# A change to a kernel

A Trainium2 kernel in raw Bass for eight cores. Each change is traced through the code before it is run; then its result is given, and at the end why.

## The inputs

From the reference program:

~~~python
kernel_name = 'mk_seq_postln_d1_jaxref_1024_1f0ce2'
~~~

The reference program's inputs, by name, type and shape, before any split over the cores:

~~~text
L0_attn_x: float32 [4, 4096, 1024]
L0_attn_W_in: float32 [1024, 1024]
L0_attn_b_in: float32 [1024]
L0_attn_B_mat: float32 [1024, 16]
L0_attn_C_mat: float32 [16, 1024]
L0_attn_W_B: float32 [1024, 1024]
L0_attn_b_B: float32 [1024]
L0_attn_W_D: float32 [1024, 1024]
L0_attn_b_D: float32 [1024]
L0_attn_W_out: float32 [1024, 1024]
L0_attn_b_out: float32 [1024]
L0_attn_W_ig: float32 [1024, 16]
L0_attn_b_ig: float32 [16]
L0_attn_W_fg: float32 [1024, 16]
L0_attn_b_fg: float32 [16]
L0_attn_gamma: float32 [1024]
L0_attn_beta: float32 [1024]
L0_ffn_w1: float32 [4096, 1024]
L0_ffn_conv_w: float32 [4096, 1, 3]
L0_ffn_conv_b: float32 [4096]
L0_ffn_w2: float32 [1024, 4096]
~~~

## The kernel

This version passes the check below. Parts that the changes do not touch are left out, as marked.

~~~python
import contextlib
import numpy as np
import ml_dtypes
import concourse.bass as bass
import concourse.mybir as mybir
from concourse.bass_utils import run_bass_kernel_spmd
F32 = mybir.dt.float32
BF16 = mybir.dt.bfloat16
I16 = mybir.dt.int16
F8 = mybir.dt.float8e4
AF = mybir.ActivationFunctionType
OP = mybir.AluOpType
AX = mybir.AxisListType.X
B, T, H, S, DH = 4, 4096, 1024, 16, 4096
EXT = T // 2 + 4
EXTP = 2176
EPS = 1e-5
NT = (EXT + 127) // 128
GM = 80
AW = 256
AWM = EXT - 7 * AW
NAG = 8
SW = 4 * AWM
RS = 5
NU = 32
NPRE = 8
GW = 256
NG = (T // 2) // GW
HW = GW + 2
NP = 16
RING = 48
MXP = 4
DQP = 10
QUANT_AT = {5: 0, 6: 1, 8: 2, 9: 3, 11: 4, 12: 5, 14: 6, 15: 7}
NSTEP = NP * (NG + 2) + 3
RQW = 384
def agroup(g):
    g0 = g * AW
    g1 = EXT if g == NAG - 1 else g0 + AW
    return g0, g1 - g0
def tile_group(t):
    g = min(t // 2, NAG - 1)
    return g, t - 2 * g
def tile_rows(t):
    return min(EXT, (t + 1) * 128) - t * 128
def group_tiles(g):
    return range(2 * g, 2 * g + 2) if g < NAG - 1 else range(2 * g, NT)
def tern_at(slot):
    k = slot - 16
    if 0 <= k < 2 * NU:
        return "t1", 1 + k // NU, k % NU
    p, m = divmod(slot - T2_SLOT, 8)
    k = 6 * p + m - 1
    if p >= 0 and 1 <= m <= 6 and k < 2 * NU:
        return "t2", 1 + k // NU, k % NU
    return None
T2_SLOT = 24 + 2 * NU
FIN_SLOT = 16 + 2 * NU
def build_stream():
    s = [("xo", 0, 0), ("xo", 0, 1)]
    s += [("w", 0, c) for c in range(8)]
    s += [("bt", 0, c) for c in range(8)] + [("it", 0, c) for c in range(8)]
    s += [("xq", i, h) for i in range(NPRE) for h in range(2)]
    s += [("w", 1, c) for c in range(8)]
    for slot in range(8, 24 * NAG):
        g, r = divmod(slot, 24)
        if r in (10, 12) and g + 1 < NAG:
            s.append(("xo", g + 1, (r - 10) // 2))
        if slot < 16:
            s.append(("w", 2, slot - 8))
        if tern_at(slot):
            s.append(tern_at(slot))
    return s
STREAM = build_stream()
PLACE = {item: i for i, item in enumerate(STREAM)}
def unit_block(w, i):
    return ((i // 4) * 128, (i % 4) * 1024) if w == 1 else (i * 128, 0)
TILE_SLOTS = {0: 0, 9: 1}
def tile_piece(slot, off):
    g, r = divmod(slot, 24)
    if g < NAG:
        for first, si in TILE_SLOTS.items():
            if r - off == first and g >= 1:
                return 2 * (g - 1) + si
        return None
    v = slot - 24 * NAG - off
    return 2 * (NAG - 1) + v // 9 if v >= 0 and v % 9 == 0 and v // 9 < 3 else None
NSLOT = 24 * NAG
LADDER_STEPS = 30
def build_nc():
    nc = bass.Bass("TRN2", target_bir_lowering=False)
    def din(name, shape, dt=F32):
        return nc.dram_tensor(name, shape, dt, kind="ExternalInput").ap()
    x_tm = din("x_tm", [EXT, H])
    xo_fm = din("xo_fm", [NAG * 2 * 128, SW])
    xq_fm = din("xq_fm", [NPRE * 2 * 128, SW])
    W_in = din("W_in", [H, H])
    W_D = din("W_D", [H, H])
    W_out = din("W_out", [H, H])
    W_in_T = din("W_in_T", [H, H])
    W_B_T = din("W_B_T", [H, H])
    B_cols = din("B_cols", [128, 8 * S])
    ig_cols = din("ig_cols", [128, 8 * S])
    fg_cols = din("fg_cols", [128, 8 * S])
    C_ext = din("C_ext", [81, H])
    b_in_cols = din("b_in_cols", [128, 8])
    b_B_cols = din("b_B_cols", [128, 8])
    b_out_cols = din("b_out_cols", [128, 8])
    b_gate = din("b_gate", [GM, 1])
    gamma_b = din("gamma_b", [128, H])
    beta_b = din("beta_b", [128, H])
    convw = din("convw", [128, 3 * 32])
    convb = din("convb", [128, 32])
    w1t_f = din("w1t_f", [H, DH])
    w2t_f = din("w2t_f", [DH, H])
    qmask = din("qmask", [128, NT])
    hsel = din("hsel", [GM, 1])
    id_f32 = din("id_f32", [128, 128])
    hs_init = din("hs_init", [81, AWM], BF16)
    out_tm = nc.dram_tensor("out_tm", [T // 2, H], F32, kind="ExternalOutput").ap()
    w1q_hbm = nc.dram_tensor("w1q_hbm", [H, DH], F8, kind="Internal").ap()
    w2q_hbm = nc.dram_tensor("w2q_hbm", [DH, H], F8, kind="Internal").ap()
    r1_hbm = nc.dram_tensor("r1_hbm", [EXT, H], F32, kind="Internal").ap()
    r1q_hbm = nc.dram_tensor("r1q_hbm", [EXTP, H], BF16, kind="Internal").ap()
    root = contextlib.ExitStack()
    st_b = contextlib.ExitStack()
    st_c = contextlib.ExitStack()
    def psum(stack, name, shape):
        return stack.enter_context(nc.psum_tensor(name, shape, F32))
    def sem(name):
        return root.enter_context(nc.semaphore(name))
    SIZES = {"small": 3616, "win": 32768, "wdx": 32768 + 16640, "wout": 32768,
# ... lines 133 to 138 left out
    def at(reg, name, shape, dt=F32):
        size = 4 if dt == F32 else 1 if dt == F8 else 2
        for n in shape[1:]:
            size *= n
        t = nc.alloc_sbuf_tensor_at(name, shape, dt, offset=fill[reg])
        fill[reg] += (size + 31) // 32 * 32
        assert fill[reg] <= start[reg] + SIZES[reg], (name, reg)
        return t
    s_idf = at("small", "s_idf", [128, 128])
    s_mean = at("small", "s_mean", [128, 2])
    dqcols = at("small", "dqcols", [128, NT])
    s_convw = at("small", "s_convw", [128, 3 * 32])
    s_convb = at("small", "s_convb", [128, 32])
# ... lines 152 to 154 left out
    tcl = [at("small", f"tcl{i}", [128, 12]) for i in range(2)]
    s_qmask = at("small", "s_qmask", [128, NT])
    s_qm127 = at("small", "s_qm127", [128, NT])
    s_hsel = at("small", "s_hsel", [GM, 1])
    s_ones = at("small", "s_ones", [128, 128])
# ... lines 160 to 183 left out
    CA = at("mid", "CA", [81, H], BF16)
# ... lines 185 to 259 left out
    tr_pe = sem("tr_pe")
    lad_v = sem("lad_v")
    lad_a = sem("lad_a")
    lad_g = sem("lad_g")
# ... lines 264 to 298 left out
    NEARLY, NMID, NLATE = 4, 12, 2
    LV, LA, LG = 11, 3, 12
    OC = 7
    def wait_loaded(eng, *item):
        i = PLACE[item]
        eng.wait_ge(st_ld[i % RS], 16 * (i // RS + 1))
    def wait_used(eng, *item):
        i = PLACE[item]
        eng.wait_ge(st_free[i % RS], i // RS + 1)
    def buf(*item):
        return stream[PLACE[item] % RS]
    def freed(*item):
        return st_free[PLACE[item] % RS]
    def wait_slot(eng, n):
        if n < 4:
            return
        g, r = divmod(n - 4, 24)
        ph, m = divmod(r, 8)
        eng.wait_ge((xp_ev, y_ev, z_ev)[ph], g * 8 + m + 1)
    def wait_stream_done(eng):
        for item in STREAM[-RS:]:
            wait_used(eng, *item)
    def wait_attention(eng, ph):
        eng.wait_ge(attn_mm, 24 * (NAG - 1) + 8 * (ph + 1))
    def wait_ladder(eng):
        eng.wait_ge(lad_v, LV * NT)
        eng.wait_ge(lad_a, LA * NT)
        eng.wait_ge(lad_g, LG * NT)
        eng.wait_ge(r1_st, 16 * NT)
        eng.wait_ge(r1q_st, 16 * (NT + 1))
    def x_index(kind, g, h):
        if kind == "xq":
            return 2 + 2 * g + h
        return h if g == 0 else 16 + 2 * g + h
    def gate_item(kind, g):
        if kind == "xq":
            return 1 + g, (1 + g) % 2, 1 + g % 2
        return (0, 0, 0) if g == 0 else (NPRE + g, 0, g % 2)
    def scan_index(kind, g):
        return g if kind == "xq" else NPRE + g
    def sp_tern_store(sp, w, i):
        k = (w - 1) * NU + i
        r0, c0 = unit_block(w, i)
        sp.wait_ge(t2_cast, k + 1)
        sp.dma_start(out=(w1q_hbm, w2q_hbm)[w - 1][r0:r0 + 128, c0:c0 + 1024],
                     in_=tb[k % 4][:]).then_inc(tb_st[k % 4], 16)
    def sp_consts_mid(sp):
        for dst, src in ((s_idf, id_f32), (s_hsel, hsel), (s_qmask, qmask), (bbc, b_B_cols),
                         (bgate, b_gate), (s_boutc, b_out_cols), (hsA[0], hs_init),
                         (hsA[1], hs_init), (s_convw, convw), (s_convb, convb)):
            sp.dma_start(out=dst[:], in_=src[:]).then_inc(c_mid, 16)
        sp.dma_start(out=xtm[0:81, :], in_=C_ext[:]).then_inc(c_mid, 16)
        sp.dma_start(out=CA[0:1, 0:AWM], in_=hs_init[1:2, :]).then_inc(c_mid, 16)
    def sp_consts_late(sp):
        sp.dma_start(out=s_gamb[:], in_=gamma_b[:]).then_inc(c_late, 16)
        sp.dma_start(out=s_betb[:], in_=beta_b[:]).then_inc(c_late, 16)
# ... lines 355 to 378 left out
    def sp_group_r1q(sp, g):
        a0 = g * GW
        if g >= 2:
            sp.wait_ge(m1_mm, NP * (g - 1))
        sp.wait_ge(r1q_st, 16 * (2 * g + 4))
        for c in range(8):
            sp.dma_start(out=r1qg[g % 2][:, c * RQW:(c + 1) * RQW],
                         in_=r1q_hbm[a0:a0 + RQW, c * 128:(c + 1) * 128],
                         transpose=True).then_inc(r1t_ld[g % 2], 16)
    def sp_stage_c(sp):
# ... lines 389 to 402 left out
        for qd in range(4):
            d = w2q[:, qd * 8 * H:(qd + 1) * 8 * H].rearrange("p (c t) -> p c t", c=8)
            sp.dma_start(out=d, in_=w2q_hbm[qd * 1024:(qd + 1) * 1024, :].rearrange(
                "(c p) t -> p c t", p=128)).then_inc(w2_ld, 16)
        for L in range(1, NG + 2):
            g2 = L - 2
            if g2 == 0:
                wait_ladder(sp)
            for tn in (2 * g2, 2 * g2 + 1) if g2 >= 0 else ():
                if tn >= 2:
                    sp.wait_ge(out_st[tn % 2], 16 * (tn // 2))
                sp.dma_start(out=o_t[tn % 2][:], in_=r1_hbm[tn * 128 + 2:tn * 128 + 130, :]
                             ).then_inc(r1g_ld[tn % 2], 16)
            if L + 1 < NG:
                sp_group_r1q(sp, L + 1)
            for tn in (2 * g2, 2 * g2 + 1) if g2 >= 0 else ():
                sp.wait_ge(o_nrm, tn + 1)
                sp.dma_start(out=out_tm[tn * 128:(tn + 1) * 128, :], in_=o_t[tn % 2][:]
                             ).then_inc(out_st[tn % 2], 16)
        for i in range(2):
            sp.wait_ge(out_st[i], 16 * NG)
    def pe_fold_b(pe, c):
        wait_loaded(pe, "bt", 0, c)
        for nh in range(2):
            mm = pe.matmul(ps_tr[0:S, nh * 512:(nh + 1) * 512], bmt[:, c * S:(c + 1) * S],
                           buf("bt", 0, c)[:, nh * 512:(nh + 1) * 512],
                           start=(c == 0), stop=(c == 7))
        mm.then_inc(freed("bt", 0, c), 1)
# ... lines 431 to 485 left out
    def pe_transposes(pe, t):
        g, si = tile_group(t)
        uw = tile_rows(t)
        pe.wait_ge(z_ev, 8 * (g + 1))
        if t >= 1:
            pe.wait_ge(lad_v, LV * (t - 1) + 4)
        for m in range(8):
            c0 = m * AWM + si * 128
            tr = pe.transpose(ps_tr[0:uw, m * 128:(m + 1) * 128],
                              zS[g % 2][:, c0:c0 + uw], s_idf[:])
        tr.then_inc(tr_pe, 1)
    def pe_chunk(pe, slot):
        g, r = divmod(slot, 24)
        ph, m = divmod(r, 8)
        g0, w = agroup(g)
        od = ps_a[:, (slot % 4) * 512:(slot % 4) * 512 + w]
# ... lines 502 to 504 left out
            wc = k * H + m * 128
            if m == 0:
                if g == 0:
                    wait_used(pe, "w", ph, k)
                if ph == 0 and k % 4 == 0:
                    pe.wait_ge(x_hi, x_index("xo", g, k // 4) + 1)
                    wait_used(pe, "xo", g, k // 4)
                elif ph > 0:
                    pe.wait_ge((xp_lo, y_lo)[ph - 1], g * 8 + k + 1)
            mh = src_h[:, k * AWM:k * AWM + w]
            ml = src_l[:, k * AWM:k * AWM + w]
            pe.matmul(od, W_hi[ph][:, wc:wc + 128], mh, start=(k == 0), stop=False)
            pe.matmul(od, W_hi[ph][:, wc:wc + 128], ml, start=False, stop=False)
            mm = pe.matmul(od, W_lo[ph][:, wc:wc + 128], mh,
                           start=False, stop=(k == 7 and ph != 1))
        if ph == 1:
            if m == 0:
                pe.wait_ge(hs_lo, g + 1)
                pe.wait_ge(ca_hi, 4)
            mm = pe.matmul(od, CA[:, m * 128:(m + 1) * 128], hsA[g % 2][:, 0:w],
                           start=False, stop=True)
        mm.then_inc(attn_mm, 1)
    def pe_stage_b(pe):
        pe_chunk(pe, 0)
        pe.wait_ge(c_early, 16 * NEARLY)
        for c in range(8):
            pe_fold_b(pe, c)
            if c in (1, 3, 5):
                pe_chunk(pe, (c + 1) // 2)
        pe.nop().then_inc(gt_mm, 1)
        pe_chunk(pe, 4)
        pe.wait_ge(c_mid, 16 * NMID)
        pe_fold_rest(pe)
        pe_gates(pe, "xo", 0)
        for i in range(NPRE):
            pe_gates(pe, "xq", i)
        for slot in range(8, NSLOT):
            pe_chunk(pe, slot)
            if tile_piece(slot, 0) is not None:
                pe_transposes(pe, tile_piece(slot, 0))
            g, r = divmod(slot, 24)
            if r == 20 and g + 1 < NAG:
                pe_gates(pe, "xo", g + 1)
            if slot == FIN_SLOT:
                pe.wait_ge(fin_v, 1)
                pe.matmul(ps_g[1][:, 0:2], s_ones[:], tsum[:], start=True, stop=True
                          ).then_inc(fin_mm, 1)
    def pe_m2(pe, g, j):
        si, r = divmod(j, 64)
        nh, c = divmod(r, 32)
        tn = 2 * g + si
        if j < 32 and c % 4 == 0:
            pe.wait_ge(q_cast, 8 * g + c // 4 + 1)
            if g == 0:
                pe.wait_ge(w2_ld, 16 * 4)
        if c == 0 and tn >= 1:
            pe.wait_ge(o_ev, 2 * (tn - 1) + nh + 1)
        mm = pe.matmul(ps_o[:, nh * 512:(nh + 1) * 512],
                       hq_b[g % 2][:, c * GW + si * 128:c * GW + si * 128 + 128],
                       w2q[:, c * H + nh * 512:c * H + nh * 512 + 512],
                       start=(c == 0), stop=(c == 31))
        if c == 31:
            mm.then_inc(m2_mm, 1)
    def pe_m1(pe, L, p):
        n = NP * L + p
        if n >= 2:
            pe.wait_ge(h_ev, n - 1)
        if p == 0:
            pe.wait_ge(r1t_ld[L % 2], 128 * (L // 2 + 1))
        if L == 0 and p % 4 == 0:
            pe.wait_ge(w1_ld[p // 4], 16)
        for i in range(2):
            m = 2 * p + i
            for c in range(8):
                mm = pe.matmul(ps_m1[n % 2][:, i * 512:i * 512 + HW],
                               w1q[:, c * DH + m * 128:c * DH + m * 128 + 128],
                               r1qg[L % 2][:, c * RQW + 1:c * RQW + 1 + HW],
                               start=(c == 0), stop=(c == 7))
        mm.then_inc(m1_mm, 1)
    def pe_dq(pe, g):
        pe.wait_ge(lad_g, LG * (2 * g + 3))
        if g >= 2:
            pe.wait_ge(mx_v, 3 * (g - 2) + 1)
        for t, c0, c1 in ((2 * g, 1, 128), (2 * g + 1, 0, 128), (2 * g + 2, 0, 3)):
            o = (t - 2 * g) * 128 + c0 - 1
            mm = pe.matmul(ps_t[:, o:o + c1 - c0],
                           dqcols[:, t:t + 1].to_broadcast([128, 128]), s_idf[:, c0:c1],
                           start=True, stop=True)
        mm.then_inc(dq_mm, 1)
    def pe_stage_c(pe):
        pe.wait_ge(z_ev, 8 * NAG)
        pe.wait_ge(gate_sg, 2 * (NPRE + NAG))
        pe.wait_ge(gate_u, NPRE + NAG)
        pe.wait_ge(fin_v, 2)
        pe_dq(pe, 0)
        for i in range(NP * (NG + 2)):
            L, p = divmod(i, NP)
            q, g2 = L - 1, L - 2
            if tile_piece(NSLOT + i, 0) is not None:
                pe_transposes(pe, tile_piece(NSLOT + i, 0))
            if i == 2 * NP:
                pe.wait_ge(lad_v, LV * NT)
            if g2 >= 0:
                for j in range(8 * p, 8 * p + 8):
                    pe_m2(pe, g2, j)
            if p == MXP + 1 and 0 <= q < NG:
                pe.wait_ge(mx_v, 3 * q + 2)
                if q >= 1:
                    pe.wait_ge(q_v, 8 * q)
                for si in range(2):
                    mm = pe.matmul(ps_s[:, si * 128:(si + 1) * 128],
                                   acol[q % 2][:, 4 + si:5 + si].to_broadcast([128, 128]),
                                   s_idf[:], start=True, stop=True)
                mm.then_inc(s2_bc, 1)
            if L < NG:
                pe_m1(pe, L, p)
            if p == DQP and L + 1 < NG:
                pe_dq(pe, L + 1)
            if p == MXP and 0 <= q < NG:
                pe.wait_ge(h_max, (NP + 1) * (q + 1))
                pe.wait_ge(dq_cp, min(L, NG - 1) + 1)
                for si in range(2):
                    tr = pe.transpose(ps_t[:, si * 128:(si + 1) * 128],
                                      rmax[:, si * 128:(si + 1) * 128], s_idf[:])
                tr.then_inc(mx_tr, 1)
    def dve_lo_stream(v, kind, g, h):
        slot = g % 2 if kind == "xo" else (g + 1) % 2
        s_ = slice(h * SW, (h + 1) * SW)
        v.wait_ge(x_hi, x_index(kind, g, h) + 1)
        v.tensor_sub(X_lo[slot][:, s_], buf(kind, g, h)[:], X_hi[slot][:, s_]
                     ).then_inc(freed(kind, g, h), 1)
    def dve_lo_weight(v, wi, c):
        s_ = slice(c * H, (c + 1) * H)
        v.wait_ge(w_hi, wi * 8 + c + 1)
        v.tensor_sub(W_lo[wi][:, s_], buf("w", wi, c)[:, 0:H], W_hi[wi][:, s_]
                     ).then_inc(freed("w", wi, c), 1)
    def dve_u(v, kind, g):
        n, bank, st = gate_item(kind, g)
        w = agroup(g)[1] if kind == "xo" else AW
        u = gs[st][64:80, AWM:AWM + w]
        v.wait_ge(gate_sg, 2 * n + 2)
        if kind == "xq" and g >= 2:
            v.wait_ge(scan_v, scan_index("xq", g - 2) + 1)
        if kind == "xo" and g >= 1:
            v.wait_ge(scan_v, scan_index("xo", g - 1) + 1)
        v.scalar_tensor_tensor(u, ps_g[bank][0:S, 0:w], bG[0:S, :], gs[st][32:48, 0:w],
                               OP.add, OP.mult).then_inc(gate_u, 1)
    def dve_scan(v, kind, g):
        n, bank, st = gate_item(kind, g)
        k = scan_index(kind, g)
        w = agroup(g)[1] if kind == "xo" else AW
        if kind == "xq" and g == 0:
            init = 0.0
        elif kind == "xo" and g == 0:
            init = hs0[:]
        else:
            pst = 1 + (g - 1) % 2 if kind == "xq" else gate_item("xo", g - 1)[2]
            pw = AW
            init = gs[pst][0:S, pw - 1:pw]
            v.wait_ge(scan_v, k)
        v.wait_ge(gate_u, n + 1)
        if kind == "xo" and g >= 2:
            v.wait_ge(hs_lo, g - 1)
        v.tensor_tensor_scan(gs[st][0:S, 0:w], gs[st][64:80, 0:w],
                             gs[st][64:80, AWM:AWM + w], init, OP.mult, OP.add
                             ).then_inc(scan_v, 1)
    def dve_hs_lo(v, g):
        w = agroup(g)[1]
        v.wait_ge(hs_hi, 2 * g + 2)
        v.tensor_sub(hsA[g % 2][32:48, 0:w], gs[g % 2][0:S, 0:w], hsA[g % 2][0:S, 0:w]
                     ).then_inc(hs_lo, 1)
    def dve_start(v):
        v.memset(s_ones[:], 1.0).then_inc(setup_v, 1)
        v.memset(dqcols[:], 0.0).then_inc(setup_v, 1)
        v.memset(s_mhalf[:], -0.5).then_inc(setup_v, 1)
        v.memset(ab[:, 0:8 * GM], 0.0).then_inc(setup_v, 1)
        v.memset(q_b[:], 0.0).then_inc(pad_v, 1)
        for h in range(2):
            dve_lo_stream(v, "xo", 0, h)
        for c in range(8):
            dve_lo_weight(v, 0, c)
        v.wait_ge(c_mid, 16 * NMID)
        v.tensor_scalar(s_qm127[:], s_qmask[:], 127.0, None, OP.mult).then_inc(setup_v, 1)
        v.wait_ge(setup_v, 5)
        v.wait_ge(c_early, 16 * NEARLY)
        v.wait_ge(ca_hi, 3)
        v.tensor_sub(CA[64:81, :], xtm[64:81, :], t_s[64:81, :].bitcast(BF16)[:, 0:H]
                     ).then_inc(ca_hi, 1)
        Gv = ab[:, 0:8 * GM].rearrange("p (c t) -> p c t", c=8)
        v.tensor_copy(Gv[:, :, 32:48], wigt[:].rearrange("p (c t) -> p c t", c=8)
                      ).then_inc(g_fill, 1)
        v.tensor_copy(Gv[:, :, 64:80], wfgt[:].rearrange("p (c t) -> p c t", c=8)
                      ).then_inc(g_fill, 1)
        for slot in range(5):
            dve_slot(v, slot)
        v.wait_ge(gt_tr, 1)
        v.tensor_copy(Gv[:, :, 0:16], ps_g[0][:, 0:8 * S].rearrange("p (c t) -> p c t", c=8)
                      ).then_inc(g_fill, 1)
        dve_slot(v, 5)
# ... lines 704 to 738 left out
    def dve_tile(v, slot):
        t = tile_piece(slot, 1)
        if t is not None:
            e, b = tile_rows(t), LV * t
            v.wait_ge(tr_pe, t + 1)
            if t >= 1:
                v.wait_ge(lad_g, LG * t)
            for h in range(2):
                v.bn_stats(bst[0][0:e, h * 6:(h + 1) * 6], ps_tr[0:e, h * 512:(h + 1) * 512]
                           ).then_inc(lad_v, 1)
            v.wait_ge(lad_v, b + 2)
            v.bn_aggr(mv[0][0:e, :], bst[0][0:e, :].rearrange("p (c s) -> p c s", c=2)
                      ).then_inc(lad_v, 1)
        t = tile_piece(slot, 2)
        if t is not None:
            e, b = tile_rows(t), LV * t
            v.wait_ge(lad_v, b + 3)
            if t >= 1:
                v.wait_ge(lad_a, LA * (t - 1) + 2)
            v.scalar_tensor_tensor(t_s[0:e, :], ps_tr[0:e, :], mv[0][0:e, 0:1],
                                   s_gamb[0:e, :], OP.subtract, OP.mult).then_inc(lad_v, 1)
        t = tile_piece(slot, 3)
        if t is not None:
            e, b = tile_rows(t), LV * t
            v.wait_ge(lad_v, b + 4)
            v.wait_ge(lad_g, LG * t + 3)
            v.scalar_tensor_tensor(t_s[0:e, :], t_s[0:e, :], lc[0:e, 1:2], xtm[0:e, :],
                                   OP.mult, OP.add).then_inc(lad_v, 1)
        t = tile_piece(slot, 4)
        if t is not None:
            e, b = tile_rows(t), LV * t
            v.wait_ge(lad_v, b + 5)
            for h in range(2):
                v.bn_stats(bst[1][0:e, h * 6:(h + 1) * 6], t_s[0:e, h * 512:(h + 1) * 512]
                           ).then_inc(lad_v, 1)
            v.wait_ge(lad_v, b + 7)
            v.bn_aggr(mv[1][0:e, :], bst[1][0:e, :].rearrange("p (c s) -> p c s", c=2)
                      ).then_inc(lad_v, 1)
        t = tile_piece(slot, 7)
        if t is not None:
            e = tile_rows(t)
            v.wait_ge(lad_a, LA * t + 1)
            v.tensor_reduce(lc[0:e, 6:7], ab[0:e, :], AX, OP.max).then_inc(lad_v, 1)
        t = tile_piece(slot, 8)
        if t is not None:
            e = tile_rows(t)
            v.wait_ge(lad_g, LG * t + 9)
            v.reciprocal(lc[0:e, 9:10], lc[0:e, 8:9]).then_inc(lad_v, 1)
        t = tile_piece(slot, 9)
        if t is not None:
# ... lines 789 to 792 left out
            v.tensor_scalar(q_i[0:e, :], t_s[0:e, :], mv[1][0:e, 0:1], lc[0:e, 11:12],
                            OP.subtract, OP.mult).then_inc(lad_v, 1)
    def dve_unit(v, slot):
        u = tern_at(slot - 1)
        if u and u[0] == "t2":
            k = (u[1] - 1) * NU + u[2]
            v.wait_ge(t2_sc, k + 1)
            if k >= 2:
                v.wait_ge(t2_cast, k - 1)
            v.tensor_scalar(tk[k % 2][:], buf(*u)[:, 0:1024], 1.49, -1.49, OP.min, OP.max
                            ).then_inc(freed(*u), 1)
    def dve_beside(v, slot):
        g, r = divmod(slot, 24)
        if r in (11, 13) and g + 1 < NAG:
            dve_lo_stream(v, "xo", g + 1, (r - 11) // 2)
# ... lines 808 to 826 left out
    def dve_slot(v, slot):
        g, r = divmod(slot, 24)
        ph, m = divmod(r, 8)
        g0, w = agroup(g)
        s_ = slice(m * AWM, m * AWM + w)
# ... lines 832 to 859 left out
    def dve_stage_b(v):
        dve_start(v)
        v.wait_ge(c_late, 16 * NLATE)
        for slot in range(8, NSLOT):
            dve_slot(v, slot)
    def dve_conv(v, n):
        p = n % NP
        for i in range(2):
            m = 2 * p + i
            k = 2 * n + i
            h = hpre[n % 2][:, i * HW:(i + 1) * HW]
            sa = sc_a[n % 2][:, i * GW:(i + 1) * GW]
            v.wait_ge(conv_a, k + 1)
            v.scalar_tensor_tensor(sa, h[:, 0:GW], s_cw[:, m:m + 1], sa, OP.mult, OP.add
                                   ).then_inc(conv_c, 1)
        for i in range(2):
            m = 2 * p + i
            k = 2 * n + i
            h = hpre[n % 2][:, i * HW:(i + 1) * HW]
            sa = sc_a[n % 2][:, i * GW:(i + 1) * GW]
            v.wait_ge(conv_c, k + 1)
            v.scalar_tensor_tensor(sa, h[:, 2:2 + GW], s_cw[:, 64 + m:65 + m], sa, OP.mult,
                                   OP.add).then_inc(conv_d, 1)
    def dve_evict(v, L, p):
        n = NP * L + p
        v.wait_ge(m1_mm, n + 1)
        if p == 0:
            v.wait_ge(dq_cp, L + 1)
        if n >= 2:
            v.wait_ge(conv_a, 2 * (n - 1))
            v.wait_ge(conv_d, 2 * (n - 1))
        v.scalar_tensor_tensor(
            hpre[n % 2][:].rearrange("p (c t) -> p c t", c=2),
            ps_m1[n % 2][:].rearrange("p (c t) -> p c t", c=2)[:, :, 0:HW], 1.0,
            dqs[L % 2][:, None, :].to_broadcast([128, 2, HW]),
            OP.mult, OP.mult).then_inc(h_ev, 1)
    def dve_mx(v, q):
        ac = acol[q % 2]
        v.wait_ge(mx_tr, q + 1)
        v.tensor_reduce(ac[:, 0:2], ps_t[:, 0:GW].rearrange("p (c t) -> p c t", c=2),
                        AX, OP.max).then_inc(mx_v, 1)
        v.wait_ge(mx_v, 3 * q + 1)
        v.reciprocal(ac[:, 2:4], ac[:, 0:2]).then_inc(cw_v, 1)
        v.wait_ge(cw_v, 2 + q)
        v.tensor_scalar(ac[:, 4:6], ac[:, 2:4], 127.0, None, OP.mult).then_inc(mx_v, 1)
        v.tensor_scalar(ac[:, 6:8], ac[:, 0:2], s_mean[:, 1:2], 1.0 / 127.0, OP.mult,
                        OP.mult).then_inc(mx_v, 1)
    def dve_quant(v, q, j):
        J = 8 * q + j
        c0 = (J % 12) * 1024
        if j == 0:
            v.wait_ge(s2_bc, q + 1)
        if J >= 2:
            v.wait_ge(q_cast, J - 1)
        v.wait_ge(conv_s, NP * q + 2 * j + 2)
        v.scalar_tensor_tensor(
            hq_i[J % 2][:].rearrange("p (c t) -> p c t", c=4),
            hact[:, c0:c0 + 1024].rearrange("p (c t) -> p c t", c=4), 1.0,
            ps_s[:, None, 0:GW].to_broadcast([128, 4, GW]),
            OP.mult, OP.mult).then_inc(q_v, 1)
    def dve_max(v, L, p):
        n = NP * L + p
        v.wait_ge(h_abs, n + 1)
        c = (NP + 1) * L + p
        if p == 0:
            if L >= 1:
                v.wait_ge(h_max, c)
            v.tensor_scalar(rmax2[:], habs[n % 2][:], 1e-5, None, OP.max
                            ).then_inc(h_max, 1)
        else:
            v.wait_ge(h_max, c)
            v.tensor_tensor(rmax2[:], rmax2[:], habs[n % 2][:], op=OP.max
                            ).then_inc(h_max, 1)
        if p == NP - 1:
            v.wait_ge(h_max, c + 1)
            if L >= 1:
                v.wait_ge(mx_tr, L)
            v.tensor_tensor(rmax[:], rmax2[:, 0:GW], rmax2[:, GW:2 * GW], op=OP.max
                            ).then_inc(h_max, 1)
    def dve_o_half(v, tn, nh):
        g, si = divmod(tn, 2)
        s_ = slice(nh * 512, (nh + 1) * 512)
        v.wait_ge(m2_mm, 2 * tn + nh + 1)
        if nh == 0:
            v.wait_ge(r1g_ld[tn % 2], 16 * (tn // 2 + 1))
            if tn >= 2:
                v.wait_ge(o_nrm, tn - 1)
        v.scalar_tensor_tensor(o_t[tn % 2][:, s_], ps_o[:, s_], acol[g % 2][:, 6 + si:7 + si],
                               o_t[tn % 2][:, s_], OP.mult, OP.add,
                               accum_out=tcl[tn % 2][:, nh:nh + 1]).then_inc(o_ev, 1)
    def dve_stage_c(v):
        wait_stream_done(v)
        wait_attention(v, 2)
        v.wait_ge(t2_cast, 2 * NU)
        for i in range(4):
            v.wait_ge(tb_st[i], 16 * 2 * NU // 4)
        v.tensor_scalar(s_cw[:, 0:96], s_convw[:, 0:96], s_mean[:, 0:1], None, OP.mult
                        ).then_inc(cw_v, 1)
        v.wait_ge(cw_v, 1)
        for i in range(NSTEP):
            L, p = divmod(i, NP)
            q = L - 1
            if p == MXP + 1 and 0 <= q < NG:
                dve_mx(v, q)
            if p in QUANT_AT and 0 <= q < NG:
                dve_quant(v, q, QUANT_AT[p])
            if i < NP * NG:
                dve_evict(v, L, p)
            if 1 <= i <= NP * NG:
                dve_conv(v, i - 1)
            if 2 <= i <= NP * NG + 1:
                dve_max(v, *divmod(i - 2, NP))
            k = (i - 4) // 4 - 2 * NP // 4
            if i % 4 == 0 and 0 <= k < 4 * NG:
                dve_o_half(v, k // 2, k % 2)
            if i < LADDER_STEPS:
                dve_tile(v, NSLOT + i)
    def act_hi_stream(a, kind, g, h):
        slot = g % 2 if kind == "xo" else (g + 1) % 2
        s_ = slice(h * SW, (h + 1) * SW)
        wait_loaded(a, kind, g, h)
        if kind == "xq" and g == 1:
            a.wait_ge(attn_mm, 8)
            a.wait_ge(gate_mm, 1)
        elif kind == "xq" and g >= 2:
            a.wait_ge(gate_mm, gate_item("xq", g - 2)[0] + 1)
        elif kind == "xo" and g == 1:
            a.wait_ge(gate_mm, gate_item("xq", 6)[0] + 1)
        elif kind == "xo" and g >= 2:
            a.wait_ge(attn_mm, 24 * (g - 1))
        a.activation(X_hi[slot][:, s_], buf(kind, g, h)[:], AF.Copy).then_inc(x_hi, 1)
    def act_hi_weight(a, wi, c):
        wait_loaded(a, "w", wi, c)
        a.activation(W_hi[wi][:, c * H:(c + 1) * H], buf("w", wi, c)[:, 0:H], AF.Copy
                     ).then_inc(w_hi, 1)
    def act_gates(a, kind, g):
        n, bank, st = gate_item(kind, g)
        w = agroup(g)[1] if kind == "xo" else AW
        a.wait_ge(gate_mm, n + 1)
        if kind == "xq" and g >= 2:
            a.wait_ge(scan_v, scan_index("xq", g - 2) + 1)
        if kind == "xo" and g >= 1:
            a.wait_ge(scan_v, scan_index("xo", g - 1))
        for r in (slice(32, 48), slice(64, 80)):
            a.activation(gs[st][r, 0:w], ps_g[bank][r, 0:w], AF.Sigmoid, bias=bG[r, :]
                         ).then_inc(gate_sg, 1)
    def act_hs_hi(a, g):
        w = agroup(g)[1]
        a.wait_ge(scan_v, scan_index("xo", g) + 1)
        if g >= 2:
            a.wait_ge(attn_mm, 24 * (g - 2) + 16)
        for r in (0, 64):
            a.activation(hsA[g % 2][r:r + S, 0:w], gs[g % 2][0:S, 0:w], AF.Copy
                         ).then_inc(hs_hi, 1)
    def act_xtm_load(a, t):
        if t >= 1:
            a.wait_ge(lad_v, LV * (t - 1) + 5)
        else:
            a.wait_ge(ca_hi, 4)
        e = tile_rows(t)
        a.dma_start(out=xtm[0:e, :], in_=x_tm[t * 128:t * 128 + e, :]).then_inc(xtm_ld, 16)
    def act_start(a):
        for dst, src in ((s_binc, b_in_cols), (bmt, B_cols), (wigt, ig_cols), (wfgt, fg_cols)):
            a.dma_start(out=dst[:], in_=src[:]).then_inc(c_early, 16)
        act_hi_stream(a, "xo", 0, 0)
        act_hi_stream(a, "xo", 0, 1)
        for c in range(8):
            act_hi_weight(a, 0, c)
        a.wait_ge(c_mid, 16 * NMID)
        a.activation(CA[0:32, :], xtm[0:32, :], AF.Copy).then_inc(ca_hi, 1)
        a.activation(CA[32:64, :], xtm[32:64, :], AF.Copy).then_inc(ca_hi, 1)
        a.activation(t_s[64:81, :].bitcast(BF16)[:, 0:H], xtm[64:81, :], AF.Copy
                     ).then_inc(ca_hi, 1)
        for slot in range(4):
            act_slot(a, slot)
        a.wait_ge(gt_mm, 1)
        wait_used(a, "bt", 0, 7)
        a.wait_ge(ca_hi, 4)
        a.activation(t_s[0:S, :], ps_tr[0:S, :], AF.Copy).then_inc(gt_ev, 1)
        for slot in range(4, 8):
            act_slot(a, slot)
        wait_used(a, "it", 0, 7)
        a.wait_ge(gt_tr, 1)
        a.activation(t_s[0:GM, :], ps_tr[0:GM, :], AF.Copy).then_inc(wgt_ev, 1)
        a.wait_ge(wgt_tr, 1)
        a.activation(WG_hi[:].rearrange("p (c t) -> p c t", c=2),
                     ps_tr[:].rearrange("p (c t) -> p c t", c=2)[:, :, 0:4 * GM], AF.Copy
                     ).then_inc(wg_hi, 1)
        for i in range(NPRE):
            act_hi_stream(a, "xq", i, 0)
            act_hi_stream(a, "xq", i, 1)
            if i == 0:
                act_gates(a, "xo", 0)
            else:
                act_gates(a, "xq", i - 1)
        act_gates(a, "xq", NPRE - 1)
        for c in range(8):
            if c == 4:
                act_hs_hi(a, 0)
            act_hi_weight(a, 1, c)
    def act_tile(a, slot):
        t = tile_piece(slot, 4)
        if t is not None and t + 1 < NT:
            act_xtm_load(a, t + 1)
        t = tile_piece(slot, 6)
        if t is not None:
            e = tile_rows(t)
            a.wait_ge(lad_g, LG * t + 6)
# ... lines 1068 to 1072 left out
        if t is not None:
            e = tile_rows(t)
            a.wait_ge(lad_v, LV * t + 9)
            a.wait_ge(lad_g, LG * t + 7)
            a.activation(ab[0:e, :], t_s[0:e, :], AF.Identity, bias=lc[0:e, 5:6],
# ... lines 1078 to 1082 left out
        if t is not None:
            e = tile_rows(t)
            a.wait_ge(lad_v, LV * t + 11)
            a.wait_ge(r1q_st, 16 * (t + 1))
            a.activation(q_b[0:e, :], q_i[0:e, :], AF.Copy).then_inc(lad_a, 1)
# ... lines 1088 to 1090 left out
    def act_beside(a, slot):
        g, r = divmod(slot, 24)
        if r in (10, 12) and g + 1 < NAG:
            act_hi_stream(a, "xo", g + 1, (r - 10) // 2)
# ... lines 1095 to 1105 left out
            wait_loaded(a, *u)
            d = buf(*u)[:, 0:1024]
            if u[0] == "t1":
                a.activation(d, d, AF.Abs, accum_out=tacc[:, k:k + 1]).then_inc(freed(*u), 1)
            else:
                if k == 0:
                    a.wait_ge(fin_v, 3)
                a.activation(d, d, AF.Identity, scale=trec[:, u[1] - 1:u[1]]
                             ).then_inc(t2_sc, 1)
        act_tile(a, slot)
    def act_slot(a, slot):
        g, r = divmod(slot, 24)
        ph, m = divmod(r, 8)
        g0, w = agroup(g)
        s_ = slice(m * AWM, m * AWM + w)
        c = g * 8 + m
        if ph == 0:
            a.wait_ge(xp_ev, c + 1)
            a.activation(pB_h[:, s_], zS[g % 2][:, s_], AF.Copy).then_inc(xp_hi, 1)
        elif ph == 1:
            od = ps_a[:, (slot % 4) * 512:(slot % 4) * 512 + w]
            a.wait_ge(attn_mm, slot + 1)
            if c >= 2:
                a.wait_ge(y_lo, c - 1)
            a.activation(yf[m % 2][:, 0:w], od, AF.Tanh).then_inc(y_ev, 1)
            a.wait_ge(y_ev, c + 1)
            a.activation(X_hi[g % 2][:, s_], yf[m % 2][:, 0:w], AF.Copy).then_inc(y_hi, 1)
        act_beside(a, slot)
    def act_stage_b(a):
        act_start(a)
        a.wait_ge(pad_v, 1)
        a.dma_start(out=r1q_hbm[EXT:EXTP, :], in_=q_b[0:EXTP - EXT, :]
                    ).then_inc(r1q_st, 16)
        for slot in range(8, NSLOT):
            act_slot(a, slot)
    def act_tap(a, n):
        p = n % NP
        a.wait_ge(h_ev, n + 1)
        if n >= 2:
            a.wait_ge(conv_s, n - 1)
        for i in range(2):
            m = 2 * p + i
            a.activation(sc_a[n % 2][:, i * GW:(i + 1) * GW],
                         hpre[n % 2][:, i * HW + 1:i * HW + 1 + GW], AF.Identity,
                         bias=s_convb[:, m:m + 1], scale=s_cw[:, 32 + m:33 + m]
                         ).then_inc(conv_a, 1)
    def act_silu(a, n):
        c0 = (n % (RING // 2)) * 2 * GW
        a.wait_ge(conv_d, 2 * n + 2)
        if n >= RING // 2:
            a.wait_ge(q_v, (n - RING // 2) // 2 + 1)
            a.wait_ge(h_abs, n - RING // 2 + 1)
        a.activation(hact[:, c0:c0 + 2 * GW], sc_a[n % 2][:], AF.Silu).then_inc(conv_s, 1)
        a.wait_ge(conv_s, n + 1)
        if n >= 2:
            a.wait_ge(h_max, (NP + 1) * ((n - 2) // NP) + (n - 2) % NP + 1)
        a.activation(habs[n % 2][:], hact[:, c0:c0 + 2 * GW], AF.Abs).then_inc(h_abs, 1)
    def act_cast(a, q, j):
        J = 8 * q + j
        a.wait_ge(q_v, J + 1)
        if q >= 2 and j == 0:
            a.wait_ge(m2_mm, 4 * (q - 1))
        a.activation(hq_b[q % 2][:, j * 1024:(j + 1) * 1024], hq_i[J % 2][:], AF.Copy
                     ).then_inc(q_cast, 1)
    def act_o_square(a, tn):
        a.wait_ge(o_ev, 2 * tn + 2)
        if tn >= 1:
            a.wait_ge(o_sq, tn)
        a.activation(sq_t[:], o_t[tn % 2][:], AF.Square, accum_out=tcl[tn % 2][:, 2:3]
                     ).then_inc(o_sq, 1)
    def act_o_norm(a, tn):
        a.wait_ge(o_col, OC * (tn + 1))
        a.activation(o_t[tn % 2][:], o_t[tn % 2][:], AF.Identity, bias=tcl[tn % 2][:, 9:10],
                     scale=tcl[tn % 2][:, 8:9]).then_inc(o_nrm, 1)
    def act_dq(a, g):
        a.wait_ge(dq_mm, g + 1)
        if g >= 2:
            a.wait_ge(h_ev, NP * (g - 1))
        a.activation(dqs[g % 2][:], ps_t[:, 0:HW], AF.Copy).then_inc(dq_cp, 1)
    def act_stage_c(a):
        wait_stream_done(a)
        wait_attention(a, 2)
        a.wait_ge(t2_cast, 2 * NU)
        a.wait_ge(cw_v, 1)
        for i in range(NSTEP):
            L, p = divmod(i, NP)
            q = L - 1
            if i == 0:
                act_dq(a, 0)
            if i < NP * NG:
                act_tap(a, i)
            if 1 <= i <= NP * NG:
                act_silu(a, i - 1)
            if p in QUANT_AT and 0 <= q < NG:
                act_cast(a, q, QUANT_AT[p])
            tn = (i - 9) // 8 - 2 * NP // 8
            if i % 8 == 1 and 0 <= tn < 2 * NG:
                act_o_square(a, tn)
            tn = (i - 10) // 8 - 2 * NP // 8
            if i % 8 == 2 and 0 <= tn < 2 * NG:
                act_o_norm(a, tn)
            if p == DQP + 1 and L + 1 < NG:
                act_dq(a, L + 1)
            if i < LADDER_STEPS:
                act_tile(a, NSLOT + i)
            if i == LADDER_STEPS:
                wait_ladder(a)
    def pool_lo_stream(gp, kind, g, h):
        slot = g % 2 if kind == "xo" else (g + 1) % 2
        s_ = slice(h * SW, (h + 1) * SW)
        gp.wait_ge(x_hi, x_index(kind, g, h) + 1)
        gp.tensor_sub(X_lo[slot][:, s_], buf(kind, g, h)[:], X_hi[slot][:, s_]
                      ).then_inc(freed(kind, g, h), 1)
    def pool_tile(gp, slot):
        t = tile_piece(slot, 0)
        if t is not None:
            e = tile_rows(t)
            gp.wait_ge(xtm_ld, 16 * (t + 1))
            gp.tensor_tensor(xtm[0:e, :], xtm[0:e, :], s_betb[0:e, :], op=OP.add
                             ).then_inc(lad_g, 1)
        t = tile_piece(slot, 2)
        if t is not None:
            e, b = tile_rows(t), LG * t
            gp.wait_ge(lad_v, LV * t + 3)
            gp.tensor_scalar(lc[0:e, 0:1], mv[0][0:e, 1:2], EPS, None, OP.add
                             ).then_inc(lad_g, 1)
            gp.wait_ge(lad_g, b + 2)
            gp.tensor_tensor(lc[0:e, 1:2], lc[0:e, 0:1], s_mhalf[0:e, :], op=OP.pow
                             ).then_inc(lad_g, 1)
        t = tile_piece(slot, 5)
        if t is not None:
            e, b = tile_rows(t), LG * t
            gp.wait_ge(lad_v, LV * t + 8)
            gp.tensor_scalar(lc[0:e, 2:3], mv[1][0:e, 1:2], EPS, None, OP.add
                             ).then_inc(lad_g, 1)
            gp.wait_ge(lad_g, b + 4)
            gp.tensor_tensor(lc[0:e, 3:4], lc[0:e, 2:3], s_mhalf[0:e, :], op=OP.pow
                             ).then_inc(lad_g, 1)
            gp.tensor_scalar(lc[0:e, 4:5], mv[1][0:e, 0:1], -1.0, None, OP.mult
                             ).then_inc(lad_g, 1)
            gp.wait_ge(lad_g, b + 6)
            gp.tensor_tensor(lc[0:e, 5:6], lc[0:e, 4:5], lc[0:e, 3:4], op=OP.mult
                             ).then_inc(lad_g, 1)
        t = tile_piece(slot, 7)
        if t is not None:
            e, b = tile_rows(t), LG * t
            gp.wait_ge(lad_v, LV * t + 9)
            gp.tensor_tensor(lc[0:e, 7:8], lc[0:e, 6:7], lc[0:e, 3:4], op=OP.mult
                             ).then_inc(lad_g, 1)
            gp.wait_ge(lad_g, b + 8)
            gp.tensor_scalar(lc[0:e, 8:9], lc[0:e, 7:8], 1e-5, None, OP.max
                             ).then_inc(lad_g, 1)
            gp.wait_ge(lad_g, b + 9)
            gp.tensor_scalar(dqcols[0:e, t:t + 1], lc[0:e, 8:9], 1.0 / 127.0, None, OP.mult
                             ).then_inc(lad_g, 1)
        t = tile_piece(slot, 8)
        if t is not None:
            e, b = tile_rows(t), LG * t
            gp.wait_ge(lad_v, LV * t + 10)
            gp.tensor_tensor(lc[0:e, 10:11], lc[0:e, 9:10], lc[0:e, 3:4], op=OP.mult
                             ).then_inc(lad_g, 1)
            gp.wait_ge(lad_g, b + 11)
            gp.tensor_tensor(lc[0:e, 11:12], lc[0:e, 10:11], s_qm127[0:e, t:t + 1],
                             op=OP.mult).then_inc(lad_g, 1)
    def pool_stage_b(gp):
        for i in range(NPRE):
            pool_lo_stream(gp, "xq", i, 1)
        gp.wait_ge(setup_v, 5)
        gp.wait_ge(c_late, 16 * NLATE)
        for slot in range(8, NSLOT + LADDER_STEPS):
            pool_tile(gp, slot)
            u = tern_at(slot - 1)
            if u and u[0] == "t2":
                k = (u[1] - 1) * NU + u[2]
                wait_used(gp, *u)
                if k >= 4:
                    gp.wait_ge(tb_st[k % 4], 16 * (k // 4))
                gp.tensor_copy(tb[k % 4][:], tk[k % 2][:], saturate=False
                               ).then_inc(t2_cast, 1)
    def pool_stage_c(gp):
        for tn in range(2 * NG):
            c, b = tcl[tn % 2], OC * tn
            gp.wait_ge(o_ev, 2 * tn + 2)
            if tn >= 2:
                gp.wait_ge(o_nrm, tn - 1)
            gp.tensor_tensor(c[:, 3:4], c[:, 0:1], c[:, 1:2], op=OP.add).then_inc(o_col, 1)
            gp.wait_ge(o_col, b + 1)
            gp.tensor_scalar(c[:, 4:5], c[:, 3:4], -1.0 / H, None, OP.mult
                             ).then_inc(o_col, 1)
            gp.wait_ge(o_col, b + 2)
            gp.tensor_tensor(c[:, 5:6], c[:, 4:5], c[:, 4:5], op=OP.mult).then_inc(o_col, 1)
            gp.wait_ge(o_sq, tn + 1)
            gp.tensor_scalar(c[:, 6:7], c[:, 2:3], 1.0 / H, EPS, OP.mult, OP.add
                             ).then_inc(o_col, 1)
            gp.wait_ge(o_col, b + 4)
# ... lines 1301 to 1309 left out
        def _(sp):
            sp_stage_b(sp)
            sp_stage_c(sp)
        @block.tensor
        def _(pe):
            pe_stage_b(pe)
            pe_stage_c(pe)
        @block.vector
        def _(v):
            dve_stage_b(v)
            dve_stage_c(v)
        @block.scalar
        def _(a):
            act_stage_b(a)
            act_stage_c(a)
        @block.gpsimd
        def _(gp):
            pool_stage_b(gp)
            pool_stage_c(gp)
    root.close()
    return nc
_NC_CACHE = {}
def _get_nc():
    if "nc" not in _NC_CACHE:
        _NC_CACHE["nc"] = build_nc()
    return _NC_CACHE["nc"]
def make_in_maps(inputs):
    f32 = np.float32
    K_EXT = EXT
    x = np.asarray(inputs["L0_attn_x"], f32)
    W_in = np.ascontiguousarray(inputs["L0_attn_W_in"], f32)
    W_B = np.ascontiguousarray(inputs["L0_attn_W_B"], f32)
    W_D = np.ascontiguousarray(inputs["L0_attn_W_D"], f32)
# ... lines 1343 to 1359 left out
    def cols16(m):
        return np.ascontiguousarray(m.reshape(8, 128, S).transpose(1, 0, 2).reshape(128, 8 * S))
    def halves(m):
        n, t, _ = m.shape
        m = m.transpose(0, 2, 1).reshape(n, 2, 4, 128, t).transpose(0, 1, 3, 2, 4)
        return np.ascontiguousarray(m.reshape(n * 2 * 128, 4 * t))
# ... lines 1366 to 1394 left out
    for c in range(8):
# ... lines 1396 to 1410 left out
        m["xq_fm"] = halves(xq)
        m["qmask"] = np.ascontiguousarray(qm.reshape(NT, 128).T)
        m["hsel"] = np.full((GM, 1), float(half), f32)
        in_maps.append(m)
    return in_maps
def kernel(**inputs):
    nc = _get_nc()
    in_maps = make_in_maps(inputs)
    res = run_bass_kernel_spmd(nc, in_maps, core_ids=list(range(8)))
    out = np.empty((B, T, H), np.float32)
    for c in range(8):
        b, half = c // 2, c % 2
        out[b, half * 2048:(half + 1) * 2048] = res.results[c]["out_tm"]
    return out
~~~

## The check

Each version is built for the chip and then run in the instruction-level simulator with its race detector on. The run must end, and the outputs must be finite and agree with the reference within bounds. A version can fail by a data race, a semaphore race, a deadlock, NaN or inf, wrong values, a read of memory that it has not written, or a refusal by the build. The simulator fills memory that was never written with NaN and refuses most reads of bytes that still belong to an earlier tile. The race detector takes semaphore waits and drains, with what follows from them, as order. Queue order serves between TensorE's matmuls and transposes, except in the row-tile case below; on another engine it does not order a compute instruction's write after an earlier compute instruction's read, whatever the distance. It also counts as data races, when nothing orders them, two engines on one PSUM bank and 32-partition quadrant, reads included; two matmuls from different row tiles of one tiling mode into one bank and quadrant; and two Pool instructions in which different Q7 cores both read or both write the same 16 partitions, the cores being counted from each operand's start partition. A wait on an engine's compute instruction covers its earlier compute instructions. Most reads of SBUF or PSUM bytes last written under another tensor's name are refused, padding included.

## Change 1, to the kernel above

~~~diff
--- before.py
+++ after.py
@@ -31,8 +31,9 @@
 RING = 48
 MXP = 4
 DQP = 10
-QUANT_AT = {5: 0, 6: 1, 8: 2, 9: 3, 11: 4, 12: 5, 14: 6, 15: 7}
-NSTEP = NP * (NG + 2) + 3
+QUANT_AT = {5: 0, 6: 1, 7: 2, 9: 3, 10: 4, 11: 5, 13: 6, 14: 7}
+M2S = NP + 12
+NSTEP = M2S + NP * NG + 3
 RQW = 384
 def agroup(g):
     g0 = g * AW
@@ -597,15 +598,15 @@
         pe.wait_ge(gate_u, NPRE + NAG)
         pe.wait_ge(fin_v, 2)
         pe_dq(pe, 0)
-        for i in range(NP * (NG + 2)):
+        for i in range(M2S + NP * NG):
             L, p = divmod(i, NP)
-            q, g2 = L - 1, L - 2
+            q, (g2, p2) = L - 1, divmod(i - M2S, NP)
             if tile_piece(NSLOT + i, 0) is not None:
                 pe_transposes(pe, tile_piece(NSLOT + i, 0))
-            if i == 2 * NP:
-                pe.wait_ge(lad_v, LV * NT)
+            if i == M2S:
+                pe.wait_ge(lad_v, LV * (NT - 1) + 4)
             if g2 >= 0:
-                for j in range(8 * p, 8 * p + 8):
+                for j in range(8 * p2, 8 * p2 + 8):
                     pe_m2(pe, g2, j)
             if p == MXP + 1 and 0 <= q < NG:
                 pe.wait_ge(mx_v, 3 * q + 2)
@@ -969,7 +970,7 @@
                 dve_conv(v, i - 1)
             if 2 <= i <= NP * NG + 1:
                 dve_max(v, *divmod(i - 2, NP))
-            k = (i - 4) // 4 - 2 * NP // 4
+            k = (i - 4 - M2S) // 4
             if i % 4 == 0 and 0 <= k < 4 * NG:
                 dve_o_half(v, k // 2, k % 2)
             if i < LADDER_STEPS:
@@ -1198,11 +1199,11 @@
                 act_silu(a, i - 1)
             if p in QUANT_AT and 0 <= q < NG:
                 act_cast(a, q, QUANT_AT[p])
-            tn = (i - 9) // 8 - 2 * NP // 8
-            if i % 8 == 1 and 0 <= tn < 2 * NG:
+            tn = (i - M2S - 9) // 8
+            if (i - M2S) % 8 == 1 and 0 <= tn < 2 * NG:
                 act_o_square(a, tn)
-            tn = (i - 10) // 8 - 2 * NP // 8
-            if i % 8 == 2 and 0 <= tn < 2 * NG:
+            tn = (i - M2S - 10) // 8
+            if (i - M2S) % 8 == 2 and 0 <= tn < 2 * NG:
                 act_o_norm(a, tn)
             if p == DQP + 1 and L + 1 < NG:
                 act_dq(a, L + 1)
~~~

### Trace

1. The hunks in order.
- Constants: `QUANT_AT` moves chunks 2, 4, 5, 6, 7 one step earlier. `M2S = NP + 12` = 28, and `NSTEP` = 28+128+3 = 159 (was 163). Touches `hq_i`, `hq_b`, `q_v`, `q_cast`.
- `pe_stage_c`: the loop runs 156 steps. The second matmul starts at step 28 instead of 32, with `g2, p2 = divmod(i - M2S, NP)`. The wait becomes `lad_v` >= 11·16+4 = 180 instead of 187. Touches `ps_o`, `m2_mm`, `hq_b`, `w2q`.
- `dve_stage_c`: `k = (i - 4 - M2S) // 4`. Touches `ps_o`, `o_t`, `tcl`, `acol`, `o_ev`.
- `act_stage_c`: o_square at i = 37+8tn and o_norm at 38+8tn. Touches `sq_t`, `tcl`, `o_t`, `o_sq`, `o_nrm`.

2. Loop bounds. Here EXT = 2052, NT = 17, NG = 8. PE: i = 28 gives g2 = 0, p2 = 0; i = 27 gives g2 = -1, skipped; i = 155 gives (7, 15), the last. DVE: i%4 == 0 holds with M2S = 28 a multiple of 4; i = 32 gives k = 0, i = 28 gives -1, i = 156 gives k = 31. ACT: o_square at i = 37 (tn 0) to 157 (tn 15); i = 29 gives -1. o_norm at 38 to 158. All are below 159. The older work also fits: conv to 128, max to 129, `dve_mx(7)` at 133, last quant at 142, and PE's last transpose and broadcast at 132 and 133. No increment is lost, so SP's final `out_st` waits of 16·8 are reachable.

3. Is `lad_v` 180 the right count for the PSUM? `ps_tr` and `ps_o` each span two banks and may be the same ones; their allocation is left out. Tile 16 has its transposes at i = 18. DVE piece 1 at 19 gives 177, 178, 179 (two `bn_stats`, one `bn_aggr`). Piece 2 at 20, the `scalar_tensor_tensor` reading `ps_tr`, gives 180. Tile 15's eleven increments end at i = 18, before tile 16's begin, so 180 identifies that read. Only DVE increments `lad_v` in the printed lines. `pe_transposes` already relies on `LV * (t - 1) + 4` to overwrite `ps_tr`. No later printed piece reads `ps_tr`. If the banks coincide, the matmul starts after the last read; `ps_o` is rewritten with `start=(c == 0)` over whole 512-column halves before DVE reads it.

4. Did the stronger wait protect anything else? The PE's m2 reads `hq_b` and `w2q` and writes `ps_o`; both reads have their own waits, `q_cast` and `w2_ld`. `o_t` is loaded by SP only after `wait_ladder(sp)`. `sq_t` is first written at ACT step 37, after `if i == LADDER_STEPS: wait_ladder(a)` at 30. `tcl` has its own allocation, and DVE's first write of it follows `r1g_ld`, hence the ladder. Nothing is left exposed.

5. Does m2 meet its casts without a cycle? For group g, casts 0..7 sit at ACT steps 16g + 21, 22, 23, 25, 26, 27, 29, 30. PE needs casts 0,1 at 16g+28; 2,3 at 29; 4,5 at 30; 6,7 at 31. The tightest is cast 7: ACT step 16g+30 needs tap 16g+30, hence DVE evict 16g+30, hence PE m1 of that step, which precedes m2 of step 31 on PE. At g = 0, cast 7 is issued before ACT's ladder wait in the same step. At g = 7 the casts end at 142, and PE needs them at 143. No cycle.

6. Are the quant buffers safe? DVE quant J >= 2 waits `q_cast` >= J-1, cast J-2 of the same `hq_i[J % 2]`. In the new runs of three, 5/6/7: chunk 2 at DVE step 7 needs the cast of chunk 0 at ACT step 5. That step needs DVE's evict and conv of step 5, already issued. Runs 9/10/11 behave alike, and 13 needs chunk 4's cast at 10. The source is guarded by `conv_s` >= 16q+2j+2; the largest, 16q+16, is reached at ACT step 16q+16. Ring reuse, silu n >= 24, waits `q_v`, and earlier quants only help it.

7. `hq_b` reuse: `act_cast` for q >= 2 at j = 0 waits `m2_mm` 4(q-1). Group q-2 finishes at PE step 28+16(q-2)+15 = 16q+11; the cast is at 16q+21. For q = 2 that is `m2_mm` 4 at PE step 43, cast at 53. Ordered.

8. `ps_o` between PE and DVE. Half k finishes at PE step 31+4k; DVE reads it at step 32+4k after `m2_mm` k+1. PE overwrites that bank two halves later behind `o_ev` 2(tn-1)+nh+1. Example tn = 1, nh = 0: PE step 36 waits `o_ev` 1, from DVE step 32. For tn = 2, nh = 1: PE step 48 waits `o_ev` 4, from DVE step 44. Each half is one 2 KiB bank, so PE and DVE never share one unsynchronised, which the PSUM page of the Trainium skill demands by bank and quadrant.

9. `acol` lifetime. Does `dve_mx(q+2)` overwrite columns 6:8 before group q's o_half reads finished? DVE order alone does not count for a write after a read. It waits `mx_tr` q+3, from PE step 16q+52. PE, at step 16q+48 (g2 = q+1, p2 = 4), waited `o_ev` 2(2q+1)+2 = 4q+4, the last o_half of group q. So the read is ordered through PE. The read after the write is also covered: m2 waits `q_cast`, cast waits `q_v`, and quant follows the `acol` writes on DVE. That matters because the Trainium skill's VectorE page says the drain does not make a same-engine read-after-write safe.

10. SP, whose loop does not change. At L = 2 it waits the ladder and loads tn 0 and 1, then group 3, then waits `o_nrm` 1 and 2. DVE needs `r1g_ld` at step 32. The ladder tail issues by ACT step 29 and DVE step 27, needing PE only through step 29; PE steps 28 to 31 need no `o_ev`, since tn = 0. At L = 3 it loads tn 2 after `out_st`; o_norm 1 is at ACT 46, while DVE needs tn 2 at 48. Group 4 then arrives for PE step 64. In general, stores for L end at ACT 16L+14 and DVE needs the next load at 16L+16. No wait points forward.

11. First use of `w2q` at step 28: `pe.wait_ge(w2_ld, 16 * 4)` still stands at g = 0. Those loads precede SP's loop; the waits in front of them are partly left out. The full ladder wait appears later, at L = 2, so no printed line makes `w2_ld` depend on PE step 28 or after.

12. Epilogue: `act_o_square(tn)` at 37+8tn needs `o_ev` 2tn+2 from DVE 36+8tn. o_norm waits Pool's `o_col`, which follows `o_ev` and `o_sq`. DVE's rewrite of `tcl` and `o_t` at tn waits `o_nrm` tn-1 (ACT 22+8tn against DVE 32+8tn) and the load. All backward.

13. Weighing: no fault found. Operands and arithmetic stay as they were. The riskiest access is the first `ps_o` matmul at step 28 over banks the ladder may have been reading, closed by `pe.wait_ge(lad_v, LV * (NT - 1) + 4)`. What remains is the hidden buffer layout and SP's hidden waits. The forecast is a pass.

Verdict before the run: it passes the check (chance of passing: 90 in 100).

### Result

The version passed the check. It also gave the right result on a Trainium2 chip.

## Why change 1 passed

A near version deadlocked:

~~~text
DeadlockException: Deadlock detected!
simulate(): machine quiescent with 5 timeline(s) still parked — deadlock:
  Core 0: ACT waits for DVE, DVE waits for PE, PE waits for ACT.
  Core 0: ACT is stuck at I-15326 (EventSemaphore, just before kernel.py:1149): h_ev (Sem169) is 31 and must be >= 32. DVE I-11988 (TensorScalarPtr, kernel.py:892) would add 1, but comes 3 instructions after I-11985, where DVE is stuck; 96 more instructions would add to it.
[cut]
~~~

From that version to this one:

~~~diff
--- before.py
+++ after.py
@@ -32,5 +32,5 @@
 MXP = 4
 DQP = 10
-QUANT_AT = {5: 0, 6: 1, 8: 2, 9: 3, 11: 4, 12: 5, 14: 6, 15: 7}
+QUANT_AT = {5: 0, 6: 1, 7: 2, 9: 3, 10: 4, 11: 5, 13: 6, 14: 7}
 M2S = NP + 12
 NSTEP = M2S + NP * NG + 3
~~~

The second matmul now starts at PE step 28, so the new risk is waiting for a cast that itself waits on later PE work. In group 0, `pe.wait_ge(q_cast, 8 * g + c // 4 + 1)` needs casts 0 and 1 at step 28, and casts 6 and 7 at step 31. All of these waits come before `pe_m1` of the same step.

The line that keeps this right is `QUANT_AT = {5: 0, 6: 1, 7: 2, 9: 3, 10: 4, 11: 5, 13: 6, 14: 7}`. It puts cast 7 at ACT step 30. The latest PE work that step needs comes through tap 30: PE's `pe_m1` of step 30, which is issued before step 31.

The near version differs only in that table, with `15: 7`, so cast 7 falls in ACT step 31, behind `act_tap(a, 31)`. That tap waits `h_ev` 32. Evict 31 would supply it, but waits `m1_mm` 32, and PE's `pe_m1` of step 31 stands behind `q_cast` 8. The message shows ACT stuck with `h_ev` at 31, needing 32, and DVE stuck three instructions before the `TensorScalarPtr` that would add 1. That is likely the `m1_mm` wait, since two `conv` waits and the evict follow it.

The rule comes from the code: queues run in order, so a wait must not need work behind it on its own queue.

The trace in hindsight. Step 5 decided it: "The tightest is cast 7", at ACT step 30 for PE step 31. It follows the chain through evict 30 to `pe_m1` of step 30. Step 13 ranks the first `ps_o` matmul as riskiest; the near version's run shows that cast 7 had a margin of only one step.

Step 3 could not see whether `ps_tr` and `ps_o` share banks. Steps 10 and 11 leaned on partly left-out ACT tile lines and SP waits. The simulator pass leaves no race or deadlock there in this version. The chip run gave the right result.

To carry over. When a consumer stage is moved earlier in a software pipeline, recompute for each chunk the step that produces it and the step that needs it. Check that the producing step does not depend on work the consumer's queue issues after its wait, as cast 7 did in the near version.
